# Patch-embedding weights packed by tap parity and loaded into their own buffer, with the constant pack, its load order and the dependent engine programs adjusted

A Trainium2 kernel in raw Bass, reviewed for correctness before it was run.

## The reference

~~~python
import numpy as np
import jax
import jax.numpy as jnp
def _softmax(x, axis=-1):
    return jax.nn.softmax(x, axis=axis)
def _gelu(x):
    return jax.nn.gelu(x, approximate=True)
def _silu(x):
    return jax.nn.silu(x)
def _sigmoid(x):
    return jax.nn.sigmoid(x)
def _layernorm(x, axis=-1, eps=1e-05):
    m = jnp.mean(x, axis=axis, keepdims=True)
    v = jnp.var(x, axis=axis, keepdims=True)
    return (x - m) / jnp.sqrt(v + eps)
def _scatter_add(tgt, idx, src, axis=0):
    return tgt.at[idx].add(src)
def _segment_sum(src, seg, n):
    return jax.ops.segment_sum(src, seg, n)
kernel_name = 'mk_vit_tower_d1_tok_img256_r4_731083'
def setup_inputs(seed: int=0):
    np.random.seed(seed)
    _w = jnp.asarray
    def _rec_inputs():
        import jax
        import jax.numpy as jnp
        _rk = jax.random.key(seed)
        x = -0.0003702 + 0.999946 * jax.random.normal(jax.random.fold_in(_rk, 1), (64, 1, 224, 224), jnp.float32)
        return x
    x = _rec_inputs()
    def _L0_tok_setup():
        import jax, jax.numpy as jnp
        import numpy as np
        PH, PW = (64, 25)
        SH, SW = (64, 12)
        def _unfold(x, ph, pw, sh, sw):
            B, C, H, W = x.shape
            nh = (H - ph) // sh + 1
            nw = (W - pw) // sw + 1
            rows = jnp.arange(nh)[:, None] * sh + jnp.arange(ph)[None, :]
            cols = jnp.arange(nw)[:, None] * sw + jnp.arange(pw)[None, :]
            p = x[:, :, rows, :]
            p = p[:, :, :, :, cols]
            p = jnp.transpose(p, (0, 2, 4, 1, 3, 5))
            return p.reshape(B, nh * nw, C * ph * pw)
        key = jax.random.key(seed)
        kx, kw = jax.random.split(key, 2)
        x = jax.random.normal(kx, (64, 1, 64, 1000), dtype=jnp.float32)
        in_dim = 1 * PH * PW
        weight = jax.random.normal(kw, (in_dim, 64), dtype=jnp.float32) / np.sqrt(in_dim).astype(np.float32)
        bias = jnp.zeros((64,), dtype=jnp.float32)
        return {'x': x, 'weight': weight, 'bias': bias}
    _L0_tok_all = _L0_tok_setup()
    _L0_tok_in = {k: v for k, v in _L0_tok_all.items() if k in ('weight', 'bias')}
    del _L0_tok_all
    def _L0_attn_setup():
        import jax, jax.numpy as jnp
        import numpy as np
        B, N, C, H = (4, 256, 64, 8)
        HD = C // H
        BN_EPS = 1e-05
        key = jax.random.key(seed)
        ks = jax.random.split(key, 6)
        def w(k, shape, sc=0.02):
            return jax.random.normal(k, shape, jnp.float32) * sc
        return {'x': jax.random.normal(ks[0], (B, N, C), jnp.float32), 'w_qkv': w(ks[1], (3 * C, C)), 'b_qkv': jnp.zeros((3 * C,), jnp.float32), 'w_proj': w(ks[2], (C, C)), 'b_proj': jnp.zeros((C,), jnp.float32), 'scale': jnp.float32(HD ** (-0.5)), 'riem_scale': jnp.float32(HD ** (-0.5)), 'grassman_scale': jnp.float32(HD ** (-0.5)), 'bn_gamma': jnp.ones((3 * H,), jnp.float32), 'bn_beta': jnp.zeros((3 * H,), jnp.float32), 'bn_mean': jnp.zeros((3 * H,), jnp.float32), 'bn_var': jnp.ones((3 * H,), jnp.float32), 'conv_w': w(ks[3], (H, 3 * H)), 'conv_b': jnp.zeros((H,), jnp.float32)}
    _L0_attn_all = _L0_attn_setup()
    _L0_attn_in = {k: v for k, v in _L0_attn_all.items() if k in ('w_qkv', 'b_qkv', 'w_proj', 'b_proj', 'scale', 'riem_scale', 'grassman_scale', 'bn_gamma', 'bn_beta', 'bn_mean', 'bn_var', 'conv_w', 'conv_b')}
    del _L0_attn_all
    def _L0_ffn_setup():
        import jax, jax.numpy as jnp
        import numpy as np
        E, D, H, TOP_K = (6, 64, 64, 2)
        ROUTER_H = D // 2
        key = jax.random.key(seed)
        ks = jax.random.split(key, 12)
        s = 1.0 / np.sqrt(D)
        sh = 1.0 / np.sqrt(H)
        sr = 1.0 / np.sqrt(ROUTER_H)
        return {'features': jax.random.normal(ks[0], (8, 1024, D), dtype=jnp.float32), 'router_w1': jax.random.uniform(ks[1], (D, ROUTER_H), jnp.float32, -s, s), 'router_b1': jnp.zeros((ROUTER_H,), jnp.float32), 'router_w2': jax.random.uniform(ks[2], (ROUTER_H, E), jnp.float32, -sr, sr), 'router_b2': jnp.zeros((E,), jnp.float32), 'expert_w1': jax.random.uniform(ks[3], (E, D, H), jnp.float32, -s, s), 'expert_b1': jnp.zeros((E, H), jnp.float32), 'expert_w2': jax.random.uniform(ks[4], (E, H, H), jnp.float32, -sh, sh), 'expert_b2': jnp.zeros((E, H), jnp.float32), 'expert_w3': jax.random.uniform(ks[5], (E, H, D), jnp.float32, -sh, sh), 'expert_b3': jnp.zeros((E, D), jnp.float32)}
    _L0_ffn_all = _L0_ffn_setup()
    _L0_ffn_in = {k: v for k, v in _L0_ffn_all.items() if k in ('router_w1', 'router_b1', 'router_w2', 'router_b2', 'expert_w1', 'expert_b1', 'expert_w2', 'expert_b2', 'expert_w3', 'expert_b3')}
    del _L0_ffn_all
    return {'x': x, 'L0_tok_weight': _L0_tok_in['weight'], 'L0_tok_bias': _L0_tok_in['bias'], 'L0_attn_w_qkv': _L0_attn_in['w_qkv'], 'L0_attn_b_qkv': _L0_attn_in['b_qkv'], 'L0_attn_w_proj': _L0_attn_in['w_proj'], 'L0_attn_b_proj': _L0_attn_in['b_proj'], 'L0_attn_scale': _L0_attn_in['scale'], 'L0_attn_riem_scale': _L0_attn_in['riem_scale'], 'L0_attn_grassman_scale': _L0_attn_in['grassman_scale'], 'L0_attn_bn_gamma': _L0_attn_in['bn_gamma'], 'L0_attn_bn_beta': _L0_attn_in['bn_beta'], 'L0_attn_bn_mean': _L0_attn_in['bn_mean'], 'L0_attn_bn_var': _L0_attn_in['bn_var'], 'L0_attn_conv_w': _L0_attn_in['conv_w'], 'L0_attn_conv_b': _L0_attn_in['conv_b'], 'L0_ffn_router_w1': _L0_ffn_in['router_w1'], 'L0_ffn_router_b1': _L0_ffn_in['router_b1'], 'L0_ffn_router_w2': _L0_ffn_in['router_w2'], 'L0_ffn_router_b2': _L0_ffn_in['router_b2'], 'L0_ffn_expert_w1': _L0_ffn_in['expert_w1'], 'L0_ffn_expert_b1': _L0_ffn_in['expert_b1'], 'L0_ffn_expert_w2': _L0_ffn_in['expert_w2'], 'L0_ffn_expert_b2': _L0_ffn_in['expert_b2'], 'L0_ffn_expert_w3': _L0_ffn_in['expert_w3'], 'L0_ffn_expert_b3': _L0_ffn_in['expert_b3']}
def reference(x, L0_tok_weight, L0_tok_bias, L0_attn_w_qkv, L0_attn_b_qkv, L0_attn_w_proj, L0_attn_b_proj, L0_attn_scale, L0_attn_riem_scale, L0_attn_grassman_scale, L0_attn_bn_gamma, L0_attn_bn_beta, L0_attn_bn_mean, L0_attn_bn_var, L0_attn_conv_w, L0_attn_conv_b, L0_ffn_router_w1, L0_ffn_router_b1, L0_ffn_router_w2, L0_ffn_router_b2, L0_ffn_expert_w1, L0_ffn_expert_b1, L0_ffn_expert_w2, L0_ffn_expert_b2, L0_ffn_expert_w3, L0_ffn_expert_b3):
    import jax
    import jax.numpy as jnp
    def _L0_tok_ref(x, weight, bias):
        import jax, jax.numpy as jnp
        import numpy as np
        PH, PW = (64, 25)
        SH, SW = (64, 12)
        def _unfold(x, ph, pw, sh, sw):
            B, C, H, W = x.shape
            nh = (H - ph) // sh + 1
            nw = (W - pw) // sw + 1
            rows = jnp.arange(nh)[:, None] * sh + jnp.arange(ph)[None, :]
            cols = jnp.arange(nw)[:, None] * sw + jnp.arange(pw)[None, :]
            p = x[:, :, rows, :]
            p = p[:, :, :, :, cols]
            p = jnp.transpose(p, (0, 2, 4, 1, 3, 5))
            return p.reshape(B, nh * nw, C * ph * pw)
        p = _unfold(x, PH, PW, SH, SW)
        return jax.nn.gelu(jnp.einsum('bnk,kd->bnd', p, weight) + bias, approximate=False)
    def _L0_attn_ref(x, w_qkv, b_qkv, w_proj, b_proj, scale, riem_scale, grassman_scale, bn_gamma, bn_beta, bn_mean, bn_var, conv_w, conv_b):
        import jax, jax.numpy as jnp
        import numpy as np
        B, N, C, H = (4, 256, 64, 8)
        HD = C // H
        BN_EPS = 1e-05
        b, n, c = x.shape
        h, hd = (H, c // H)
        qkv = (x @ w_qkv.T + b_qkv).reshape(b, n, 3, h, hd).transpose(2, 0, 3, 1, 4)
        q, k, v = (qkv[0], qkv[1], qkv[2])
        qgr, _ = jnp.linalg.qr(q)
        kgr, _ = jnp.linalg.qr(k)
        attn_grass = jnp.einsum('bhnd,bhmd->bhnm', qgr, kgr) ** 2 * grassman_scale
        dots = jnp.einsum('bhnd,bhmd->bhnm', q, k)
        attn_eucl = dots * scale
        attn_riem = dots ** 2 * riem_scale
        a = jnp.concatenate([attn_eucl, attn_riem, attn_grass], axis=1)
        inv = (bn_gamma * jax.lax.rsqrt(bn_var + BN_EPS))[:, None, None]
        a = (a - bn_mean[:, None, None]) * inv + bn_beta[:, None, None]
        a = jnp.einsum('oc,bcnm->bonm', conv_w, a) + conv_b[None, :, None, None]
        a = jax.nn.softmax(a, axis=-1)
        out = jnp.einsum('bhnm,bhmd->bhnd', a, v)
        out = out.transpose(0, 2, 1, 3).reshape(b, n, c)
        return out @ w_proj.T + b_proj
    def _L0_ffn_ref(features, router_w1, router_b1, router_w2, router_b2, expert_w1, expert_b1, expert_w2, expert_b2, expert_w3, expert_b3):
        import jax, jax.numpy as jnp
        import numpy as np
        E, D, H, TOP_K = (6, 64, 64, 2)
        ROUTER_H = D // 2
        rh = jax.nn.relu(features @ router_w1 + router_b1)
        expert_logits = jax.nn.softmax(rh @ router_w2 + router_b2, axis=-1)
        top_w, top_i = jax.lax.top_k(expert_logits, TOP_K)
        routing_weights = jax.nn.softmax(top_w, axis=-1)
        h1 = jax.nn.relu(jnp.einsum('bsd,edh->bseh', features, expert_w1) + expert_b1)
        h2 = jax.nn.relu(jnp.einsum('bseh,ehf->bsef', h1, expert_w2) + expert_b2)
        expert_out = jnp.einsum('bsef,efo->bseo', h2, expert_w3) + expert_b3
        sel = jnp.take_along_axis(expert_out, top_i[:, :, :, None], axis=2)
        combined = jnp.sum(sel * routing_weights[..., None], axis=2)
        return combined
    h = _L0_tok_ref(x, L0_tok_weight, L0_tok_bias)
    h = h + _L0_attn_ref(_layernorm(h, axis=-1), L0_attn_w_qkv, L0_attn_b_qkv, L0_attn_w_proj, L0_attn_b_proj, L0_attn_scale, L0_attn_riem_scale, L0_attn_grassman_scale, L0_attn_bn_gamma, L0_attn_bn_beta, L0_attn_bn_mean, L0_attn_bn_var, L0_attn_conv_w, L0_attn_conv_b)
    h = h + _L0_ffn_ref(_layernorm(h, axis=-1), L0_ffn_router_w1, L0_ffn_router_b1, L0_ffn_router_w2, L0_ffn_router_b2, L0_ffn_expert_w1, L0_ffn_expert_b1, L0_ffn_expert_w2, L0_ffn_expert_b2, L0_ffn_expert_w3, L0_ffn_expert_b3)
    return h
_drawn_inputs = setup_inputs
def setup_inputs(seed=0):
    import zlib
    import numpy as np
    out = dict(_drawn_inputs(seed))
    spreads = {'L0_tok_bias': (0.0, 0.1),
     'L0_attn_b_qkv': (0.0, 0.1),
     'L0_attn_b_proj': (0.0, 0.1),
     'L0_attn_bn_gamma': (1.0, 0.6),
     'L0_attn_bn_beta': (0.0, 0.8),
     'L0_attn_bn_mean': (0.0, 0.8),
     'L0_attn_bn_var': (1.0, 0.6),
     'L0_attn_conv_b': (0.0, 0.8),
     'L0_ffn_router_b1': (0.0, 0.1),
     'L0_ffn_router_b2': (0.0, 0.1),
     'L0_ffn_expert_b1': (0.0, 0.463),
     'L0_ffn_expert_b2': (0.0, 0.1),
     'L0_ffn_expert_b3': (0.0, 0.1)}
    factors = {'L0_attn_w_qkv': 4.177, 'L0_attn_conv_w': 8.0}
    for name, (base, spread) in spreads.items():
        noise = np.random.default_rng([zlib.crc32(name.encode()), seed]).standard_normal(out[name].shape)
        drawn = base * np.exp(spread * noise) if base else spread * noise
        out[name] = jnp.asarray(drawn.astype(out[name].dtype))
    for name, factor in factors.items():
        out[name] = (out[name] * factor).astype(out[name].dtype)
    return out
~~~

## The kernel before

This version passed the check below.

Parts that the change does not touch are left out, as marked.

~~~python
from contextlib import ExitStack
import concourse.bass as bass
from concourse import mybir
B, IMG = 64, 224
PH, PW, SH, SW = 64, 25, 64, 12
NH = (IMG - PH) // SH + 1
NW = (IMG - PW) // SW + 1
N = NH * NW
C, H = 64, 8
D = C // H
E, RH = 6, 32
EPS = 1e-5
PAIRS = B // 2
COLS = PAIRS * N
GROUPS = 4
GP = PAIRS // GROUPS
GN = GP * N
NC4 = 4
NI = 13
HI = H * NI
XW = SW * (NW - 1) + PW
SP = GP // 2
SN = SP * N
STEPS = 2 * GROUPS
STRIPS = SP * NH
PER = NW + 2
RAWS, ROWS = 3, 3
XG = STRIPS * PER * SW
HS = STRIPS // 2
EN = HS * NW
DVE_PHASES = (8, 8, 8, 8, 8, 8, 8, 4)
WO1 = 13
TT = 2 * N
T2 = PAIRS // 2
BP = PAIRS // 2
BT = T2 // 2
EW = 2 * E
ROUTE_LOGITS = 3
ROUTE_TOP = ROUTE_LOGITS + 3 + 3 * (E - 1) + 2
ROUTE_ALL = ROUTE_TOP + 9
def _columns():
    at, where = 0, {}
    for name, n in [("vec", 32), ("tok", PW * C),
                    ("ident", 128), ("eye64", 64), ("center", 128), ("avg2", 2), ("headmask", H), ("eye8", D * D),
                    ("wq", 128), ("wk", 128), ("wv_a", C), ("wv_b", C),
                    ("conv", 3 * HI), ("wproj", 128), ("wr1", 2 * RH), ("wr2", 2 * E), ("b3", 128), ("erow", EW),
                    ("w1", 3 * 128), ("w2", 3 * 128), ("w3", 3 * C)]:
        where[name] = (at, at + n)
        at += n
    return where, at
COL, NCOLS = _columns()
VEC = {n: i for i, n in enumerate(
    ["tok_bias", "bq", "bk", "bv", "bproj", "br1", "br2", "b1_0", "b1_1", "b1_2", "b2_0", "b2_1", "b2_2",
     "gamma_0", "gamma_1", "gamma_2", "beta_0", "beta_1", "beta_2", "mean_0", "mean_1", "mean_2",
     "var_0", "var_1", "var_2", "conv_b", "scale_0", "scale_1", "scale_2", "eps"])}
def vit_tower_kernel(nc, x, wpack, out):
    f32 = mybir.dt.float32
    f32r = mybir.dt.float32r
    ALU = mybir.AluOpType
    ACT = mybir.ActivationFunctionType
    AX = mybir.AxisListType.X
    ds = bass.ds
    with ExitStack() as ctx:
        def sb(name, shape, dtype=f32):
            return ctx.enter_context(nc.sbuf_tensor(name, shape, dtype))
        bank = [ctx.enter_context(nc.psum_tensor(f"bank{i}", [128, 512], f32)) for i in range(8)]
        W = sb("weights", [128, NCOLS])
        def w(name, rows=128):
            a, b = COL[name]
            return W[0:rows, a:b]
        def vec(name, rows=128, n=1):
            a = COL["vec"][0] + VEC[name]
            return W[0:rows, a:a + n]
        ident = w("ident")
        h_sb = sb("h", [128, COLS])
        q_sb = sb("q", [128, COLS + 4])
        k_sb = sb("k", [128, COLS])
        n_sb = sb("normed", [128, COLS])
        KBD = sb("kbd", [128, PAIRS * 4 * N])
        VBD = sb("vbd", [128, PAIRS * H * 2 * (D + 1)])
        xc = sb("centered", [128, 2 * GN])
        sq = sb("square", [128, 2 * GN])
        var_eps = sb("var_eps", [TT, 2 * GROUPS * 8])
        rstd = sb("rstd", [TT, 2 * GROUPS * 8])
        tokens_qk = sb("tokens_qk", [64, 2 * 4 * 128])
        grams = sb("grams", [128, D * H * 32])
        atop = sb("first_tokens", [128, D * 32])
        convw = sb("convw", [HI, 3 * HI])
        mixc = sb("mixc", [HI, 16])
        qbd = [sb(f"qbd{u}", [128, NC4 * HI]) for u in range(2)]
        on = [sb(f"heads{u}", [96, 128]) for u in range(2)]
        pr = [sb(f"probs{u}", [HI, NC4 * 128]) for u in range(2)]
        pixels_sb = [sb("pixels0", [128, RAWS * XG]), sb("pixels1", [128, ROWS * XG])]
        wt = sb("weights_t", [2 * EW, 2 * GN], f32r)
        erows = sb("erows", [2 * EW, EW * C], f32r)
        xhl = sb("x_parts", [128, 2 * 2 * GN], f32r)
        w1h, w1l = sb("w1_high", [128, 3 * 128], f32r), sb("w1_low", [128, 3 * 128], f32r)
        kbd = KBD[:, :].rearrange("p (a g k n) -> p a g k n", a=PAIRS, g=2, k=2)
        vbd = VBD[:, :].rearrange("p (a h g d) -> p a h g d", a=PAIRS, h=H, g=2)
        def raw(e):
            return pixels_sb[0][:, (e % RAWS) * XG:(e % RAWS + 1) * XG]
        def phases(e):
            return pixels_sb[1][:, (e % ROWS) * XG:(e % ROWS + 1) * XG].rearrange("p (u a j) -> p u a j", u=SW, a=STRIPS)
        at = [0]
        def part(b, n):
            a = at[0]
            at[0] += n
            assert at[0] <= (RAWS * XG, ROWS * XG)[b], at[0]
            return pixels_sb[b][:, a:a + n]
        qk_tok = [tokens_qk[0:N, u * 512:(u + 1) * 512] for u in range(2)]
        aug = part(0, 4 * D * 3 * D)
# ... lines 112 to 125 left out
        pts = [part(1, NC4 * HI) for _ in range(2)]
        rmax = [part(1, 8) for _ in range(2)]
        rmaxc = [part(1, 8) for _ in range(2)]
        rsum = [part(1, 16) for _ in range(2)]
        rh = part(1, 2 * GN)
        lg = part(1, 2 * GN)
        whl = part(1, T2 * 2 * EW)
        NR = 2 * E * BT
        rt = [part(1, NR) for _ in range(7)]
        r1 = [part(1, 2 * BT) for _ in range(4)]
        outt = [part(1, GN) for _ in range(2)]
        S = {n: ctx.enter_context(nc.semaphore(n)) for n in """
            w_embed w_taps w_rest pix0 pix1 pix2 pix3 pix4 pix5 pix6 pix7 sort_v sort_a raw_pads embed gelu_done prep prep_pow
            half_s xc_done sq_done cen_mm var_mm eps_s pow_s bc_mm xn_done
            zero_kbd zero_vbd zero_bdm pads
            q_mm k_mm q_done k_done kbd_k tok_tr v_mm qk_tok_done v_tok_done
            gram_mm gs_done atop_cp atop_mm g_mm aug_done elim pivots qr_pow lu linv_done sel_mm
            mstep z_mm bd_done kp_mm kp_done cvec_mm cvec
            qbd_ready dots sq3 mix rmax_s rmaxc_s sub_s exp_s tr_s pt_s av_s rsum_s on_s ot_s o_done
            proj_mm h_attn xc2_done sq2_done cen2_mm var2_mm eps2_s pow2_s bc2_mm xn2_done
            rh_mm rh_done lg_mm lg_done lt_mm route route_exp wt_mm wt_done
            erows_done w1h_done w1l_done x_high x_low l1 h1_done l2 h2_done spread scaled third outt_done out_tr tiles_out stored
            """.split()}
        def gram_rows(t):
            c = 4 * (t % BT)
            return grams[:, :].rearrange("p (d h a) -> p d h a", d=D, h=H)[:, :, :, c:c + 4]
        def gram_bank():
            return bank[7][:, 0:4 * C].rearrange("p (a h d) -> p d h a", a=4, h=H)
        block = ctx.enter_context(nc.Block())
        outf = out[:, :, :].rearrange("b n c -> (b n) c")
        def gcols(g):
            return slice(g * GN, (g + 1) * GN)
        def spread_bank(n, j):
            return bank[(4, 6, 7)[j] if n >= 4 else 4]
        def output_bank(g):
            return bank[0 if g == GROUPS - 1 else 5]
        def x_parts(g, half):
            a = (2 * (g % 2) + half) * GN
            return xhl[:, a:a + GN]
        def slot(buf, g):
            return buf[:, (g % 2) * GN:(g % 2 + 1) * GN]
        def to_phases(eng, copy, e, lo, hi, done):
            eng.wait_ge(S[f"pix{e}"], 16 * 6)
            eng.wait_ge(S["raw_pads"], 1)
            if e >= ROWS:
                eng.wait_ge(S["embed"], e - ROWS + 1)
            src = raw(e).rearrange("p (a j u) -> p u a j", a=STRIPS, j=PER)
            copy(phases(e)[:, lo:hi], src[:, lo:hi]).then_inc(S[done], 1)
        def norm_parts(buf, g, tag=""):
            a = (GROUPS * (tag == "2") + g) * 8
            return buf[:, a:a + 8]
        @block.sync
        def _(sp):
            t0 = COL["tok"][0]
            t1, b = t0 + WO1 * C, COL["tok"][1]
            sp.dma_start(W[:, 0:t1], wpack[:, 0:t1]).then_inc(S["w_embed"], 16)
            for e in range(STEPS):
                if e >= RAWS:
                    sp.wait_ge(S["sort_v"], e - RAWS + 1)
                    sp.wait_ge(S["sort_a"], e - RAWS + 1)
                dst = raw(e).rearrange("p (a c) -> p a c", a=STRIPS)
                for s in range(2):
                    b0 = s * PAIRS + e * SP
                    src = x[b0:b0 + SP, 0, 0:2 * SH, 0:XW].rearrange("b r c -> r b c")
                    sp.dma_start(dst[:, HS * s:HS * s + SP, 0:XW], src).then_inc(S[f"pix{e}"], 16)
                    for r in range(2):
                        src = x[b0 + 2 * r:b0 + 2 * r + 2, 0, 2 * SH:3 * SH, 0:XW].rearrange("b r c -> r b c")
                        sp.dma_start(dst[64 * r:64 * r + 64, HS * s + SP:HS * s + HS, 0:XW], src).then_inc(S[f"pix{e}"], 16)
                if e == 0:
                    sp.dma_start(W[:, t1:b], wpack[:, t1:b]).then_inc(S["w_taps"], 16)
                if e == 1:
                    sp.dma_start(W[:, b:NCOLS], wpack[:, b:NCOLS]).then_inc(S["w_rest"], 16)
            for g in range(GROUPS):
                sp.wait_ge(S["tiles_out"], g + 1)
                tiles = osb[0:TT, g * 4 * 2 * C:(g + 1) * 4 * 2 * C].rearrange("p (t h c) -> p h t c", h=2, c=C)
                for half in range(2):
                    r0 = half * COLS + g * GN
                    sp.dma_start(outf[r0:r0 + GN, :].rearrange("(t p) c -> p t c", p=TT),
                                 tiles[:, half]).then_inc(S["stored"], 16)
            sp.wait_ge(S["stored"], 16 * 2 * GROUPS)
        @block.gpsimd
        def _(pool):
            pool.memset(pixels_sb[0][:, :].rearrange("p (a c) -> p a c", c=PER * SW)[:, :, XW:], 0.0).then_inc(S["raw_pads"], 1)
            pool.memset(VBD[:, :], 0.0).then_inc(S["zero_vbd"], 1)
            for u in range(2):
# ... lines 211 to 249 left out
            pool.wait_ge(S["kbd_k"], GROUPS)
            pool.wait_ge(S["sort_v"], STEPS)
            pool.wait_ge(S["sort_a"], STEPS)
            pool.memset(bdm, 0.0).then_inc(S["zero_bdm"], 1)
            pool.wait_ge(S["zero_bdm"], 1)
# ... lines 255 to 257 left out
            pool.wait_ge(S["kbd_k"], 2 * GROUPS)
            pool.wait_ge(S["w_rest"], 16)
            for s in range(PAIRS):
                block_queries(s, s % 2, s >= 2)
# ... lines 262 to 269 left out
        def pairs(eng, step, lo, hi):
            assert (hi - lo) % 2 == 0 and lo % 2 == 0
            with eng.Fori(0, (hi - lo) // 2) as i:
                for u in range(2):
                    step(2 * i + (lo + u), u, True)
        @block.scalar
        def _(act):
# ... lines 277 to 281 left out
            def squares_ln2(g):
# ... lines 283 to 285 left out
                nc.scalar.activation(slot(sq, g), slot(xc, g), ACT.Square).then_inc(S["sq2_done"], 1)
            def center(g):
                if g >= 2:
                    act.wait_ge(S["xn_done"], g - 1)
                nc.scalar.activation(slot(xc, g), bank[2][:, 0:GN], ACT.Copy).then_inc(S["xc_done"], 1)
            def std_ln(g, var_bank, tag=""):
                act.wait_ge(S[f"var{tag}_mm"], g + 1)
                nc.scalar.activation(norm_parts(var_eps, g, tag), bank[var_bank][0:TT, 500:508], ACT.Sqrt,
                                     bias=vec("eps", TT)).then_inc(S[f"eps{tag}_s"], 1)
            def pivot_roots(b):
                act.wait_ge(S["pivots"], b + 1)
                nc.scalar.activation(small[:, 32:64], small[:, 0:32], ACT.Sqrt).then_inc(S["qr_pow"], 1)
            def act_copy(dst, src):
                return nc.scalar.activation(dst, src, ACT.Copy)
            def sort(e):
                to_phases(act, act_copy, e, DVE_PHASES[e], SW, "sort_a")
            def gelu(g):
                act.wait_ge(S["embed"], 2 * g + 2)
                for r in range(2):
                    src = bank[r][:, 0:2 * EN].rearrange("p (e a j) -> p e a j", e=2, j=NW)
                    dst = h_sb[:, gcols(g)].rearrange("p (e a i j) -> p e a i j", e=2, a=SP, i=NH)
                    nc.scalar.activation(dst[:, :, :, r, :], src[:, :, 0:SP, :], ACT.Gelu,
                                         bias=vec("tok_bias")).then_inc(S["gelu_done"], 1)
                    nc.scalar.activation(dst[:, :, 2 * r:2 * r + 2, 2, :], src[:, :, SP:HS, :], ACT.Gelu,
                                         bias=vec("tok_bias")).then_inc(S["gelu_done"], 1)
            def queries(g):
                act.wait_ge(S["q_mm"], g + 1)
                nc.scalar.activation(q_sb[:, gcols(g)], bank[4][:, 0:GN], ACT.Identity,
                                     bias=vec("bq")).then_inc(S["q_done"], 1)
            def keys(g):
                act.wait_ge(S["k_mm"], g + 1)
                nc.scalar.activation(k_sb[:, gcols(g)], bank[5][:, 0:GN], ACT.Identity,
                                     bias=vec("bk")).then_inc(S["k_done"], 1)
            def value_tokens(t):
                act.wait_ge(S["zero_vbd"], 3)
# ... lines 321 to 332 left out
                act.wait_ge(S["gram_mm"], t + 1)
                if t == BT:
                    act.wait_ge(S["g_mm"], 1)
                nc.scalar.activation(gram_rows(t), gram_bank(), ACT.Copy).then_inc(S["gs_done"], 1)
            def grass_keys(b):
                for g in (2 * b, 2 * b + 1):
                    act.wait_ge(S["kp_mm"], g + 1)
                    for half in range(2):
                        r = slice(64 * half, 64 * half + 64)
                        nc.scalar.activation(kbd[r, g * GP:(g + 1) * GP, half, 1, :],
                                             bank[2 + 4 * b + g % 2][r, 0:GN].rearrange("p (a n) -> p a n", n=N),
                                             ACT.Copy).then_inc(S["kp_done"], 1)
            act.wait_ge(S["w_embed"], 16)
            sort(0)
            sort(1)
            sort(2)
            act.wait_ge(S["w_rest"], 16)
            nc.scalar.activation(mixc[0:HI, 0:3], vec("var_0", HI, 3), ACT.Sqrt, bias=vec("eps", HI)).then_inc(S["prep_pow"], 1)
            gelu(0)
            sort(3)
            squares_ln(0)
            center(0)
            sort(4)
            std_ln(0, 3)
            queries(0)
            gelu(1)
            squares_ln(1)
            center(1)
            value_tokens(0)
            value_tokens(1)
# ... lines 363 to 365 left out
            queries(1)
            sort(5)
            for t in range(4, BT):
                value_tokens(t)
            sort(6)
            sort(7)
            gelu(2)
            squares_ln(2)
            center(2)
            std_ln(2, 3)
            pivot_roots(0)
# ... lines 377 to 384 left out
            squares_ln(3)
            center(3)
            qk_tokens(BT + 3)
            value_tokens(BT + 3)
# ... lines 389 to 417 left out
            def heads_out(s):
                act.wait_ge(S["ot_s"], s + 1)
                nc.scalar.activation(n_sb[:, ds(s * N, N)], bank[5][:, 0:N], ACT.Identity,
                                     bias=vec("bv")).then_inc(S["o_done"], 1)
            def step(s, u, steady=False):
                if steady or 2 <= s < PAIRS + 2:
# ... lines 424 to 435 left out
            def router_hidden(b):
                for g in (2 * b, 2 * b + 1):
                    act.wait_ge(S["rh_mm"], g + 1)
                    nc.scalar.activation(slot(rh, g)[0:2 * RH], bank[6 + g % 2][0:2 * RH, 0:GN], ACT.Relu,
                                         bias=vec("br1", 2 * RH)).then_inc(S["rh_done"], 1)
            def router_logits(b):
                for g in (2 * b, 2 * b + 1):
# ... lines 443 to 445 left out
                    nc.scalar.activation(slot(lg, g)[0:2 * E], bank[6 + g % 2][0:2 * E, 0:GN], ACT.Identity,
                                         bias=vec("br2", 2 * E)).then_inc(S["lg_done"], 1)
            def router_exp(b, k):
                act.wait_ge(S["route"], b * ROUTE_ALL + (ROUTE_LOGITS, ROUTE_TOP)[k])
# ... lines 450 to 457 left out
            def expert_part(n, j):
                if j < 3:
# ... lines 460 to 463 left out
                    nc.scalar.activation(h1[m % 2], bank[m % 2][:, 0:GN], ACT.Relu,
                                         bias=vec(f"b1_{j}")).then_inc(S["h1_done"], 1)
                if j >= 1:
                    m = 3 * n + j - 1
# ... lines 468 to 470 left out
                    nc.scalar.activation(h2[n % 4][:, (j - 1) * GN:j * GN], bank[2 + m % 2][:, 0:GN], ACT.Relu,
                                         bias=vec(f"b2_{j - 1}")).then_inc(S["h2_done"], 1)
            def tiles_out(g):
                act.wait_ge(S["out_tr"], g + 1)
# ... lines 475 to 533 left out
        def _(dve):
            count = {}
            def link(ins, name):
                count[name] = count.get(name, 0) + 1
                ins.then_inc(S[name], 1)
                dve.wait_ge(S[name], count[name])
            def sort(e):
                to_phases(dve, nc.vector.tensor_copy, e, 0, DVE_PHASES[e], "sort_v")
            def center2(g):
# ... lines 543 to 558 left out
            def keys(g):
                dve.wait_ge(S["k_mm"], g + 1)
                nc.vector.tensor_scalar(k_sb[:, gcols(g)], bank[5][:, 0:GN], vec("bk"), None, ALU.add).then_inc(S["k_done"], 1)
            def qk_tokens(t):
                dve.wait_ge(S["tok_tr"], t + 1)
# ... lines 564 to 569 left out
            A = aug.rearrange("p (h d c) -> p h d c", h=4, d=D)
# ... lines 571 to 577 left out
            def qr_load(b):
                if b == 0:
                    dve.wait_ge(S["w_rest"], 16)
                    dve.wait_ge(S["sort_v"], STEPS)
                    dve.wait_ge(S["sort_a"], STEPS)
                nc.vector.tensor_copy(A[:, :, :, 2 * D:3 * D],
                                      w("eye8").rearrange("p (d c) -> p d c", d=D).unsqueeze(1)
# ... lines 585 to 633 left out
            def q_times_k(b):
# ... lines 635 to 637 left out
                J = D // 2
# ... lines 639 to 669 left out
            sort(2)
            dve.wait_ge(S["w_rest"], 16)
            dve.wait_ge(S["prep_pow"], 1)
            link(nc.vector.reciprocal(mixc[0:HI, 3:6], mixc[0:HI, 0:3]), "prep")
            link(nc.vector.tensor_tensor(mixc[0:HI, 6:9], mixc[0:HI, 3:6], vec("gamma_0", HI, 3), ALU.mult), "prep")
# ... lines 675 to 682 left out
            dve.wait_ge(S["cvec_mm"], 1)
            nc.vector.tensor_tensor(mixc[0:HI, 15:16], bank[7][0:HI, 508:509], vec("conv_b", HI), ALU.add).then_inc(S["cvec"], 1)
            variance_eps(0, 3)
            sort(4)
# ... lines 687 to 917 left out
        def _(pe):
            def embed(e, between={}):
                g = e // 2
                for u in range(PW):
                    for f in between.get(u, ()):
                        f()
                    if u == 0:
                        pe.wait_ge(S["sort_v"], e + 1)
                        if e % 2 == 0 and g >= 1:
                            pe.wait_ge(S["gelu_done"], 4 * g)
                    if u == DVE_PHASES[e]:
                        pe.wait_ge(S["sort_a"], e + 1)
                    if e == 0 and u == WO1:
                        pe.wait_ge(S["w_taps"], 16)
                    j = u // SW
                    for r in range(2):
                        rr = slice(64 * r, 64 * r + 64)
                        for s in range(2):
                            last = nc.tensor.matmul(bank[r][64 * s:64 * s + 64, (e % 2) * EN:(e % 2 + 1) * EN],
                                                    w("tok")[rr, u * C:(u + 1) * C],
                                                    phases(e)[rr, u % SW, HS * s:HS * s + HS, j:j + NW],
                                                    start=(u == 0), stop=(u == PW - 1))
                last.then_inc(S["embed"], 1)
            def center(g, center_bank, src, tag=""):
                nc.tensor.matmul(bank[center_bank][:, 0:GN], w("center"), src[:, gcols(g)],
                                 start=True, stop=True).then_inc(S[f"cen{tag}_mm"], 1)
            def variance(g, var_bank, tag=""):
                for t in range(4):
                    last = nc.tensor.matmul(bank[var_bank][0:TT, 500 + 2 * t:502 + 2 * t], slot(sq, g)[:, t * TT:(t + 1) * TT],
                                            w("avg2"), start=True, stop=True)
                last.then_inc(S[f"var{tag}_mm"], 1)
            def broadcast(g, bc_bank, tag=""):
                pe.wait_ge(S[f"pow{tag}_s"], g + 1)
                for t in range(4):
                    for half in range(2):
                        r = norm_parts(rstd, g, tag)[:, 2 * t + half:2 * t + half + 1].to_broadcast([TT, C])
                        last = nc.tensor.matmul(bank[bc_bank][64 * half:64 * half + 64, t * TT:(t + 1) * TT], r,
                                                ident[0:TT, 0:TT], start=True, stop=True)
                last.then_inc(S[f"bc{tag}_mm"], 1)
            def center1(g):
                pe.wait_ge(S["gelu_done"], 4 * (g + 1))
                if g >= 1:
                    pe.wait_ge(S["xc_done"], g)
                    pe.wait_ge(S["sq_done"], g)
                if g == 2:
                    pe.wait_ge(S["aug_done"], 2)
                center(g, 2, h_sb)
            def variance1(g):
                pe.wait_ge(S["sq_done"], g + 1)
# ... lines 967 to 973 left out
            def q_and_k(g):
                pe.wait_ge(S["xn_done"], g + 1)
                if g >= 1:
                    pe.wait_ge(S["qk_tok_done"], 4 * g)
                nc.tensor.matmul(bank[4][:, 0:GN], w("wq"), n_sb[:, gcols(g)], start=True, stop=True).then_inc(S["q_mm"], 1)
                nc.tensor.matmul(bank[5][:, 0:GN], w("wk"), n_sb[:, gcols(g)], start=True, stop=True).then_inc(S["k_mm"], 1)
            def tokens(t):
                pe.wait_ge(S["q_done"], t // 4 + 1)
# ... lines 982 to 1021 left out
            def gram_blocks(b):
# ... lines 1023 to 1025 left out
                for n in range(D):
                    for hh in range(4):
                        for i in range(4):
                            h = 4 * (i % 2) + hh
                            last = nc.tensor.matmul(bank[3 + 4 * b][32 * i:32 * i + 32, n * 32 + hh * D:n * 32 + (hh + 1) * D],
                                                    grams[:, (n * H + h) * 32:(n * H + h + 1) * 32],
                                                    ident[:, 32 * i + hh * D:32 * i + (hh + 1) * D], start=True, stop=True)
                last.then_inc(S["g_mm"], 1)
            def select_q_and_k(b):
# ... lines 1035 to 1038 left out
                for k in range(2):
                    for jh in range(2):
                        last = nc.tensor.matmul(bank[2 + 4 * b][64 * jh:64 * jh + 64, k * 128:(k + 1) * 128], ident[:, k:128:2],
                                                li[:, :, jh * 32:(jh + 1) * 32], start=True, stop=True)
                last.then_inc(S["sel_mm"], 1)
            def m_to_columns(b):
                pe.wait_ge(S["mstep"], (D // 2 + 3) * (b + 1))
                for c in range(D):
                    for i in range(4):
                        last = nc.tensor.matmul(bank[3 + 4 * b][32 * i:32 * i + 32, c * BP:(c + 1) * BP], mmat[:, c * 32:(c + 1) * 32],
                                                w("eye64")[:, BP * i:BP * (i + 1)], start=True, stop=True)
                last.then_inc(S["z_mm"], 1)
            def grass_keys(b):
                for g in (2 * b, 2 * b + 1):
                    pe.wait_ge(S["bd_done"], 4 * b + 2 * (g % 2) + 2)
                    if g % 2 == 1:
                        pe.wait_ge(S["bd_done"], 4 * b + 4)
                    for a in range(GP):
                        p = g * GP + a
                        i = (g % 2) * GP + a
                        for half in range(2):
                            last = nc.tensor.matmul(bank[2 + 4 * b + g % 2][64 * half:64 * half + 64, a * N:(a + 1) * N],
                                                    bdm[:, i * 128 + 64 * half:i * 128 + 64 * half + 64],
                                                    k_sb[:, p * N:(p + 1) * N], start=True, stop=True)
                    last.then_inc(S["kp_mm"], 1)
            pe.wait_ge(S["w_embed"], 16)
            for _ in range(4):
                nc.tensor.matmul(bank[7][:, 0:GN], w("tok")[:, 0:128], w("tok")[:, 0:GN], start=True, stop=True)
            def at(f, *args):
                return lambda: f(*args)
            def cvec():
                pe.wait_ge(S["prep"], 8)
                for k in range(3):
                    last = nc.tensor.matmul(bank[7][0:HI, 508:509], w("conv", HI)[:, k * HI:(k + 1) * HI], mixc[0:HI, k:k + 1],
                                            start=(k == 0), stop=(k == 2))
                last.then_inc(S["cvec_mm"], 1)
            embed(0)
            embed(1)
            pe.wait_ge(S["w_rest"], 16)
            embed(2, {10: [at(center1, 0)], 22: [cvec]})
            embed(3, {0: [at(variance1, 0)], 9: [at(broadcast1, 0)], 18: [at(q_and_k, 0)]})
            embed(4, {8: [at(center1, 1), at(tokens, 0)], 10: [at(tokens, 1), at(gram, 0)], 12: [at(variance1, 1)],
                      14: [at(tokens, 2), at(gram, 1)], 16: [at(broadcast1, 1)], 17: [at(tokens, 3), at(gram, 2)],
                      20: [at(q_and_k, 1)], 22: [at(gram, 3)]})
            embed(5, {3: [at(tokens, 4)], 8: [at(tokens, 5), at(gram, 4)], 13: [at(tokens, 6), at(gram, 5)],
                      18: [at(tokens, 7), at(gram, 6)], 23: [at(gram, 7), at(first_rows, 0)]})
            embed(6, {2: [at(gram_blocks, 0)], 12: [at(center1, 2)], 20: [at(variance1, 2)]})
            embed(7, {3: [at(broadcast1, 2)], 9: [at(q_and_k, 2)], 17: [at(tokens, 8)], 21: [at(tokens, 9), at(gram, 8)]})
            tokens(10)
            gram(9)
# ... lines 1089 to 1107 left out
            pe.wait_ge(S["v_tok_done"], 2 * T2)
            pe.wait_ge(S["gelu_done"], 4 * GROUPS)
            def all_dots(s, u, wait):
                pe.wait_ge(S["qbd_ready"], s + 1)
# ... lines 1112 to 1147 left out
            def out_transposes(s, u, wait):
                pe.wait_ge(S["on_s"], s + 1)
                if wait:
                    pe.wait_ge(S["o_done"], s)
                nc.tensor.transpose(bank[5][:, 0:96], on[u][:, :], ident[0:96, 0:96]).then_inc(S["ot_s"], 1)
            def step(s, u, steady=False):
                if steady or s < PAIRS:
# ... lines 1155 to 1163 left out
            def project(b):
                pe.wait_ge(S["o_done"], (b + 1) * BP)
                for g in (2 * b, 2 * b + 1):
                    if b == 1:
                        pe.wait_ge(S["wt_done"], 2)
                    nc.tensor.matmul(bank[6 + g % 2][:, 0:GN], w("wproj"), n_sb[:, gcols(g)],
                                     start=True, stop=True).then_inc(S["proj_mm"], 1)
            def center2(b):
                pe.wait_ge(S["h_attn"], 2 * b + 2)
# ... lines 1173 to 1182 left out
            def router_hidden(b):
                for g in (2 * b, 2 * b + 1):
                    pe.wait_ge(S["xn2_done"], g + 1)
                    nc.tensor.matmul(bank[6 + g % 2][0:2 * RH, 0:GN], w("wr1"), q_sb[:, gcols(g)],
                                     start=True, stop=True).then_inc(S["rh_mm"], 1)
            def router_logits(b):
                for g in (2 * b, 2 * b + 1):
                    pe.wait_ge(S["rh_done"], g + 1)
                    nc.tensor.matmul(bank[6 + g % 2][0:2 * E, 0:GN], w("wr2", 2 * RH), slot(rh, g)[0:2 * RH],
                                     start=True, stop=True).then_inc(S["lg_mm"], 1)
            def router_transposes(b):
                pe.wait_ge(S["lg_done"], 2 * b + 2)
# ... lines 1195 to 1206 left out
            def expert_part(n, j):
# ... lines 1208 to 1219 left out
                if j >= 1:
# ... lines 1221 to 1224 left out
                    nc.tensor.matmul(bank[2 + m % 2][:, 0:GN], w("w2")[:, (j - 1) * 128:j * 128], h1[m % 2],
                                     start=True, stop=True).then_inc(S["l2"], 1)
            def spread(n, j):
                g, half = divmod(n, 2)
# ... lines 1229 to 1237 left out
                col = (E * half + 2 * j) * C
                nc.tensor.matmul(spread_bank(n, j)[:, 0:GN], erows[:, col:col + 128], slot(wt, g), start=True, stop=True).then_inc(S["spread"], 1)
            def third_layer(g, j):
                if j == 0:
# ... lines 1242 to 1282 left out
            for n in range(1, 8):
                for j in range(4):
                    expert_part(n, j)
                    if n <= 3 and j >= 1:
                        spread(n, j - 1)
                    elif n >= 6 and j >= 1:
                        spread(n - 2, j - 1)
                    if n in (2, 4) and j >= 1:
                        third_layer(n // 2 - 1, j - 1)
                    elif n in (3, 5) and j == 0:
                        output_tiles(n // 2 - 1)
                    if (n, j) in between:
# ... lines 1295 to 1298 left out
                third_layer(2, j)
                spread(7, j)
            third_layer(3, 0)
            output_tiles(2)
            third_layer(3, 1)
            third_layer(3, 2)
            output_tiles(3)
def _pack(np, f):
    P = np.zeros((128, NCOLS), np.float32)
    def at(name):
        a, b = COL[name]
        return P[:, a:b]
    tok = f["L0_tok_weight"].reshape(PH, PW * C)
    at("tok")[:] = np.concatenate([tok, tok])
    V = at("vec")
    def rep(a, times):
        return np.concatenate([a] * times)
    bqkv = f["L0_attn_b_qkv"]
    V[:, VEC["tok_bias"]] = rep(f["L0_tok_bias"], 2)
    for i, n in enumerate(("bq", "bk", "bv")):
        V[:, VEC[n]] = rep(bqkv[i * C:(i + 1) * C], 2)
    V[:, VEC["bproj"]] = rep(f["L0_attn_b_proj"], 2)
    V[0:2 * RH, VEC["br1"]] = rep(f["L0_ffn_router_b1"], 2)
    V[0:2 * E, VEC["br2"]] = rep(f["L0_ffn_router_b2"], 2)
    for j in range(3):
        V[:, VEC[f"b1_{j}"]] = f["L0_ffn_expert_b1"][2 * j:2 * j + 2].reshape(-1)
        V[:, VEC[f"b2_{j}"]] = f["L0_ffn_expert_b2"][2 * j:2 * j + 2].reshape(-1)
    for k in range(3):
        for src, n in (("gamma", "gamma"), ("beta", "beta"), ("mean", "mean"), ("var", "var")):
            V[0:HI, VEC[f"{n}_{k}"]] = np.repeat(f[f"L0_attn_bn_{src}"][k * H:(k + 1) * H], NI)
        V[:, VEC[f"scale_{k}"]] = f[("L0_attn_scale", "L0_attn_riem_scale", "L0_attn_grassman_scale")[k]]
    V[0:HI, VEC["conv_b"]] = np.repeat(f["L0_attn_conv_b"], NI)
    V[:, VEC["eps"]] = EPS
    at("ident")[:] = np.eye(128)
    at("eye64")[0:64] = np.eye(64)
    at("eye64")[64:128] = np.eye(64)
    for half in range(2):
        s = slice(64 * half, 64 * half + 64)
        at("center")[s, s] = np.eye(64) - 1.0 / 64
        at("avg2")[s, half] = 1.0 / 64
        for h in range(H):
            at("headmask")[64 * half + D * h:64 * half + D * h + D, h] = 1.0
        at("wq")[s, s] = f["L0_attn_w_qkv"][0:C].T
        at("wk")[s, s] = f["L0_attn_w_qkv"][C:2 * C].T
        at(("wv_a", "wv_b")[half])[s, :] = f["L0_attn_w_qkv"][2 * C:].T
        at("wproj")[s, s] = f["L0_attn_w_proj"].T
        at("wr1")[s, RH * half:RH * half + RH] = f["L0_ffn_router_w1"]
        at("wr2")[RH * half:RH * half + RH, E * half:E * half + E] = f["L0_ffn_router_w2"]
        for part in range(2):
            r = EW * part + E * half
            at("b3")[r:r + E, s] = f["L0_ffn_expert_b3"]
            at("erow")[r:r + E, E * half:E * half + E] = np.eye(E)
        for e in range(E):
            c0 = (e // 2) * 128 + 64 * (e % 2)
            at("w1")[s, c0:c0 + 64] = f["L0_ffn_expert_w1"][e]
    for e in range(E):
# ... lines 1355 to 1357 left out
        at("w3")[r:r + 64, (e // 2) * C:(e // 2 + 1) * C] = f["L0_ffn_expert_w3"][e]
    at("eye8")[:] = np.eye(D).reshape(-1)
    for k in range(3):
        for i in range(NI):
            rows = at("conv")[i:HI:NI]
            rows[:, k * HI + i:(k + 1) * HI:NI] = f["L0_attn_conv_w"][:, k * H:(k + 1) * H].T
    return P
def kernel(**inputs):
    import numpy as _np
# ... lines 1367 to 1372 left out
    x = nc.dram_tensor("in_x_dram", (B, 1, IMG, IMG), f32, kind="ExternalInput").ap()
    wp = nc.dram_tensor("in_w_dram", (128, NCOLS), f32, kind="ExternalInput").ap()
    out = nc.dram_tensor("out_0_dram", (B, N, C), f32, kind="ExternalOutput").ap()
    vit_tower_kernel(nc, x, wp, out)
    r = _run(nc, [arrays], core_ids=[0])
    return r.results[0]["out_0_dram"]
~~~

## The change

The tap weights used to be packed twice in DRAM, as two identical 64-row halves. They are now packed once, even taps in rows 0–63 and odd taps in rows 64–127. Four DMAs expand them into a `taps` buffer that serves both row halves of the array. All other constants arrive later in a single load counted by `w_rest`, so `w_taps` disappears and the engines wait on `w_embed` and `w_rest` alone. The variance matmul takes its two averaging columns out of a 128-wide `avg` block with a strided slice.

~~~diff
--- before.py
+++ after.py
@@ -28,9 +28,10 @@
 XG = STRIPS * PER * SW
 HS = STRIPS // 2
 EN = HS * NW
 DVE_PHASES = (8, 8, 8, 8, 8, 8, 8, 4)
-WO1 = 13
+WO = (PW + 1) // 2
+TOK = WO * C
 TT = 2 * N
 T2 = PAIRS // 2
 BP = PAIRS // 2
 BT = T2 // 2
@@ -39,10 +40,10 @@
 ROUTE_TOP = ROUTE_LOGITS + 3 + 3 * (E - 1) + 2
 ROUTE_ALL = ROUTE_TOP + 9
 def _columns():
     at, where = 0, {}
-    for name, n in [("vec", 32), ("tok", PW * C),
-                    ("ident", 128), ("eye64", 64), ("center", 128), ("avg2", 2), ("headmask", H), ("eye8", D * D),
+    for name, n in [("tok", TOK), ("vec", 32),
+                    ("ident", 128), ("eye64", 64), ("center", 128), ("avg", 128), ("headmask", H), ("eye8", D * D),
                     ("wq", 128), ("wk", 128), ("wv_a", C), ("wv_b", C),
                     ("conv", 3 * HI), ("wproj", 128), ("wr1", 2 * RH), ("wr2", 2 * E), ("b3", 128), ("erow", EW),
                     ("w1", 3 * 128), ("w2", 3 * 128), ("w3", 3 * C)]:
         where[name] = (at, at + n)
@@ -63,14 +64,18 @@
     with ExitStack() as ctx:
         def sb(name, shape, dtype=f32):
             return ctx.enter_context(nc.sbuf_tensor(name, shape, dtype))
         bank = [ctx.enter_context(nc.psum_tensor(f"bank{i}", [128, 512], f32)) for i in range(8)]
-        W = sb("weights", [128, NCOLS])
+        W = sb("weights", [128, NCOLS - TOK])
+        taps = sb("taps", [128, 2 * TOK])
         def w(name, rows=128):
             a, b = COL[name]
-            return W[0:rows, a:b]
+            return W[0:rows, a - TOK:b - TOK]
+        def tap(u, r):
+            a = (u % 2) * TOK + (u // 2) * C
+            return taps[64 * r:64 * r + 64, a:a + C]
         def vec(name, rows=128, n=1):
-            a = COL["vec"][0] + VEC[name]
+            a = COL["vec"][0] - TOK + VEC[name]
             return W[0:rows, a:a + n]
         ident = w("ident")
         h_sb = sb("h", [128, COLS])
         q_sb = sb("q", [128, COLS + 4])
@@ -134,9 +139,9 @@
         rt = [part(1, NR) for _ in range(7)]
         r1 = [part(1, 2 * BT) for _ in range(4)]
         outt = [part(1, GN) for _ in range(2)]
         S = {n: ctx.enter_context(nc.semaphore(n)) for n in """
-            w_embed w_taps w_rest pix0 pix1 pix2 pix3 pix4 pix5 pix6 pix7 sort_v sort_a raw_pads embed gelu_done prep prep_pow
+            w_embed w_rest pix0 pix1 pix2 pix3 pix4 pix5 pix6 pix7 sort_v sort_a raw_pads embed gelu_done prep prep_pow
             half_s xc_done sq_done cen_mm var_mm eps_s pow_s bc_mm xn_done
             zero_kbd zero_vbd zero_bdm pads
             q_mm k_mm q_done k_done kbd_k tok_tr v_mm qk_tok_done v_tok_done
             gram_mm gs_done atop_cp atop_mm g_mm aug_done elim pivots qr_pow lu linv_done sel_mm
@@ -175,11 +180,12 @@
             a = (GROUPS * (tag == "2") + g) * 8
             return buf[:, a:a + 8]
         @block.sync
         def _(sp):
-            t0 = COL["tok"][0]
-            t1, b = t0 + WO1 * C, COL["tok"][1]
-            sp.dma_start(W[:, 0:t1], wpack[:, 0:t1]).then_inc(S["w_embed"], 16)
+            for par in range(2):
+                for r in range(2):
+                    sp.dma_start(taps[64 * r:64 * r + 64, par * TOK:(par + 1) * TOK],
+                                 wpack[64 * par:64 * par + 64, 0:TOK]).then_inc(S["w_embed"], 16)
             for e in range(STEPS):
                 if e >= RAWS:
                     sp.wait_ge(S["sort_v"], e - RAWS + 1)
                     sp.wait_ge(S["sort_a"], e - RAWS + 1)
@@ -190,12 +196,10 @@
                     sp.dma_start(dst[:, HS * s:HS * s + SP, 0:XW], src).then_inc(S[f"pix{e}"], 16)
                     for r in range(2):
                         src = x[b0 + 2 * r:b0 + 2 * r + 2, 0, 2 * SH:3 * SH, 0:XW].rearrange("b r c -> r b c")
                         sp.dma_start(dst[64 * r:64 * r + 64, HS * s + SP:HS * s + HS, 0:XW], src).then_inc(S[f"pix{e}"], 16)
-                if e == 0:
-                    sp.dma_start(W[:, t1:b], wpack[:, t1:b]).then_inc(S["w_taps"], 16)
                 if e == 1:
-                    sp.dma_start(W[:, b:NCOLS], wpack[:, b:NCOLS]).then_inc(S["w_rest"], 16)
+                    sp.dma_start(W[:, :], wpack[:, TOK:NCOLS]).then_inc(S["w_rest"], 16)
             for g in range(GROUPS):
                 sp.wait_ge(S["tiles_out"], g + 1)
                 tiles = osb[0:TT, g * 4 * 2 * C:(g + 1) * 4 * 2 * C].rearrange("p (t h c) -> p h t c", h=2, c=C)
                 for half in range(2):
@@ -299,8 +303,9 @@
                 return nc.scalar.activation(dst, src, ACT.Copy)
             def sort(e):
                 to_phases(act, act_copy, e, DVE_PHASES[e], SW, "sort_a")
             def gelu(g):
+                act.wait_ge(S["w_rest"], 16)
                 act.wait_ge(S["embed"], 2 * g + 2)
                 for r in range(2):
                     src = bank[r][:, 0:2 * EN].rearrange("p (e a j) -> p e a j", e=2, j=NW)
                     dst = h_sb[:, gcols(g)].rearrange("p (e a i j) -> p e a i j", e=2, a=SP, i=NH)
@@ -341,10 +346,9 @@
                         r = slice(64 * half, 64 * half + 64)
                         nc.scalar.activation(kbd[r, g * GP:(g + 1) * GP, half, 1, :],
                                              bank[2 + 4 * b + g % 2][r, 0:GN].rearrange("p (a n) -> p a n", n=N),
                                              ACT.Copy).then_inc(S["kp_done"], 1)
-            act.wait_ge(S["w_embed"], 16)
-            sort(0)
+                        sort(0)
             sort(1)
             sort(2)
             act.wait_ge(S["w_rest"], 16)
             nc.scalar.activation(mixc[0:HI, 0:3], vec("var_0", HI, 3), ACT.Sqrt, bias=vec("eps", HI)).then_inc(S["prep_pow"], 1)
@@ -926,16 +930,14 @@
                         if e % 2 == 0 and g >= 1:
                             pe.wait_ge(S["gelu_done"], 4 * g)
                     if u == DVE_PHASES[e]:
                         pe.wait_ge(S["sort_a"], e + 1)
-                    if e == 0 and u == WO1:
-                        pe.wait_ge(S["w_taps"], 16)
                     j = u // SW
                     for r in range(2):
                         rr = slice(64 * r, 64 * r + 64)
                         for s in range(2):
                             last = nc.tensor.matmul(bank[r][64 * s:64 * s + 64, (e % 2) * EN:(e % 2 + 1) * EN],
-                                                    w("tok")[rr, u * C:(u + 1) * C],
+                                                    tap(u, r),
                                                     phases(e)[rr, u % SW, HS * s:HS * s + HS, j:j + NW],
                                                     start=(u == 0), stop=(u == PW - 1))
                 last.then_inc(S["embed"], 1)
             def center(g, center_bank, src, tag=""):
@@ -943,9 +945,9 @@
                                  start=True, stop=True).then_inc(S[f"cen{tag}_mm"], 1)
             def variance(g, var_bank, tag=""):
                 for t in range(4):
                     last = nc.tensor.matmul(bank[var_bank][0:TT, 500 + 2 * t:502 + 2 * t], slot(sq, g)[:, t * TT:(t + 1) * TT],
-                                            w("avg2"), start=True, stop=True)
+                                            w("avg")[:, 0:128:64], start=True, stop=True)
                 last.then_inc(S[f"var{tag}_mm"], 1)
             def broadcast(g, bc_bank, tag=""):
                 pe.wait_ge(S[f"pow{tag}_s"], g + 1)
                 for t in range(4):
@@ -1060,11 +1062,11 @@
                             last = nc.tensor.matmul(bank[2 + 4 * b + g % 2][64 * half:64 * half + 64, a * N:(a + 1) * N],
                                                     bdm[:, i * 128 + 64 * half:i * 128 + 64 * half + 64],
                                                     k_sb[:, p * N:(p + 1) * N], start=True, stop=True)
                     last.then_inc(S["kp_mm"], 1)
-            pe.wait_ge(S["w_embed"], 16)
+            pe.wait_ge(S["w_embed"], 16 * 4)
             for _ in range(4):
-                nc.tensor.matmul(bank[7][:, 0:GN], w("tok")[:, 0:128], w("tok")[:, 0:GN], start=True, stop=True)
+                nc.tensor.matmul(bank[7][:, 0:GN], taps[:, 0:128], taps[:, 0:GN], start=True, stop=True)
             def at(f, *args):
                 return lambda: f(*args)
             def cvec():
                 pe.wait_ge(S["prep"], 8)
@@ -1307,10 +1309,14 @@
     P = np.zeros((128, NCOLS), np.float32)
     def at(name):
         a, b = COL[name]
         return P[:, a:b]
-    tok = f["L0_tok_weight"].reshape(PH, PW * C)
-    at("tok")[:] = np.concatenate([tok, tok])
+    tok = f["L0_tok_weight"].reshape(PH, PW, C)
+    ta = at("tok").reshape(128, WO, C)
+    for w in range(PW):
+        v, par = divmod(w, 2)
+        ta[64 * par:64 * par + 64, v] = tok[:, w]
+    at("tok")[:] = ta.reshape(128, -1)
     V = at("vec")
     def rep(a, times):
         return np.concatenate([a] * times)
     bqkv = f["L0_attn_b_qkv"]
@@ -1334,9 +1340,9 @@
     at("eye64")[64:128] = np.eye(64)
     for half in range(2):
         s = slice(64 * half, 64 * half + 64)
         at("center")[s, s] = np.eye(64) - 1.0 / 64
-        at("avg2")[s, half] = 1.0 / 64
+        at("avg")[s, s] = 1.0 / 64
         for h in range(H):
             at("headmask")[64 * half + D * h:64 * half + D * h + D, h] = 1.0
         at("wq")[s, s] = f["L0_attn_w_qkv"][0:C].T
         at("wk")[s, s] = f["L0_attn_w_qkv"][C:2 * C].T
~~~

## The check

The check is the build for the chip, then a run in the instruction-level simulator with its race detector on. The run must end, and the outputs must be finite and agree with the reference within bounds. The ways it can end:

A. it passes
B. a data race: two accesses to the same memory (SBUF, PSUM or DRAM) that nothing orders, a PSUM bank conflict among them
C. a semaphore race: a wait that different increments can meet, or an increment or clear that is not ordered with a wait and can change what the wait sees
D. deadlock or hang: instructions wait on each other for ever, whether the build finds the cycle, the simulator stops, or the run times out
E. NaN or inf turns up in an output or on the way
F. wrong values: finite, but they differ from the reference by more than the check allows
G. a read of memory that was never written or still holds another tile's data, or an access out of bounds
H. the build refuses the kernel: no space, an operand or instruction that the hardware rules do not allow, or a check of the builder such as low-precision accumulation
I. the chip stops the program with an error

## The review, before the run

**Least trusted place: the start of the scalar program.** The diff removes `act.wait_ge(S["w_embed"], 16)`, and `sort(0)` reappears twelve spaces deeper. That depth is the body of `for half in range(2):` inside scalar `grass_keys`. The text is legal Python, so the builder raises nothing. The straight-line scalar program now opens with `sort(1)`, `sort(2)`, and `sort(0)` is emitted only when `grass_keys` runs, once per `g` and `half`.

**Effect on phases(0).** `DVE_PHASES[0]` is 8, so VectorE fills `phases(0)[:, 0:8]` and ScalarE should fill `[:, 8:12]`. Nothing else writes that part of `pixels_sb[1]` this early; the `part(1, ...)` tiles are used much later.

PE's `embed(0)` waits for `sort_a >= 1` at `u == 8`. The wait is met by `sort(1)`, whose increment is now the first. Taps 8–11 then read `phases(0)[rr, u % SW, ...]`, which no instruction has written. The simulator holds NaN there; if the read is let through, banks 0 and 1 accumulate NaN and `gelu(0)` would carry it into `h_sb`.

**Effect on the counts.** Every `sort_a` threshold is now met one sort late.
- `embed(1)` needs 2, given by `sort(2)`. `embed(2)` needs 3, given by `sort(3)`. `embed(3)` needs 4, given by `sort(4)`.
- `embed(4)` needs 5 at `u == 8`, and the fifth increment is `sort(5)`.
- ScalarE reaches `sort(5)` only after `queries(1)`, which waits for `q_mm >= 2`.
- PE issues `q_and_k(1)` at `u == 20` of `embed(4)`, behind its own `sort_a` wait.
- The two engines therefore block each other for good, if the run gets that far. The unwritten read comes four embeds earlier.

**Races on the raw and phase slots.** The late counts only make waits stricter. Raw slot 0 is refilled after `sort_v >= 1` and `sort_a >= 1`, and ScalarE no longer reads it early. `sort(3)` overwrites slot 0 of the phases after `embed >= 1`. No unordered pair appears before the faults above.

**Checked and found safe**
- Tap layout: packing puts tap `w` at rows `64*par`, block `w // 2`. The DMAs copy that half to both row halves at column `par*TOK`. `tap(u, r)` reads `(u % 2)*TOK + (u // 2)*C`, which agrees. The missing 26th tap is zero in `P`, so the DMAs define all of `taps`.
- `w_embed`: four DMAs of 16 make 64, and PE waits `16 * 4`. The warm-up reads `taps[:, 0:408]`, inside 1664 columns.
- Columns: `tok` is first in `COL`, so subtracting `TOK` in `w` and `vec` matches `wpack[:, TOK:NCOLS]` landing in `W[:, :]`.
- Bias: `tok_bias` now arrives with `w_rest`, and `gelu` gained that wait. The DVE and PE code shown also waits on `w_rest` before using other constants.
- `avg`: columns 0 and 64 are exactly the old `avg2` columns, and the matmul still writes two columns per tile.
- Dropping the scalar `w_embed` wait is harmless in itself, because `sort` reads only pixels.
- Space: the change adds 190 fp32 columns, or 760 bytes per partition. The visible buffers total about 199 KB, below the roughly 208 KiB that the Trainium skill's SBUF page gives as usable.

**Which failure shows first.** The earliest illegal event is PE's read of the unwritten `phases(0)[:, 8:12]`. It may be reported as a NaN on the way. If the simulator lets NaN pass through the engines, the `sort_a` cycle at `embed(4)` stops the run before any output is compared.

Chances: A 1%, B 3%, C 2%, D 32%, E 23%, F 1%, G 36%, H 1%, I 1%.

Forecast: G

## The result

The version read memory that it had not written, or went out of bounds.

~~~text
RuntimeError: Attempt to read data for sbuf tensor pixels1 (id: 30) accessed memory that's uninitialized
~~~

## The repair

A later version passed the same check. Against the failing version:

~~~diff
--- before.py
+++ after.py
@@ -341,19 +341,19 @@
                 nc.scalar.activation(gram_rows(t), gram_bank(), ACT.Copy).then_inc(S["gs_done"], 1)
             def grass_keys(b):
                 for g in (2 * b, 2 * b + 1):
                     act.wait_ge(S["kp_mm"], g + 1)
                     for half in range(2):
                         r = slice(64 * half, 64 * half + 64)
                         nc.scalar.activation(kbd[r, g * GP:(g + 1) * GP, half, 1, :],
                                              bank[2 + 4 * b + g % 2][r, 0:GN].rearrange("p (a n) -> p a n", n=N),
                                              ACT.Copy).then_inc(S["kp_done"], 1)
-                        sort(0)
+            sort(0)
             sort(1)
             sort(2)
             act.wait_ge(S["w_rest"], 16)
             nc.scalar.activation(mixc[0:HI, 0:3], vec("var_0", HI, 3), ACT.Sqrt, bias=vec("eps", HI)).then_inc(S["prep_pow"], 1)
             gelu(0)
             sort(3)
             squares_ln(0)
             center(0)
             sort(4)
~~~

## Why

**The fault.** The diff takes two lines from the start of the scalar program, `act.wait_ge(S["w_embed"], 16)` and `sort(0)`. It puts `sort(0)` back deeper, inside `for half in range(2):` of the scalar `grass_keys`. Python accepts this: the call is legal in that loop body, and `sort` is a name of the enclosing scalar program. The straight-line scalar program now opens with `sort(1)`.

**From that line to the message.** `phases(e)` is a slot of `pixels_sb[1]`, the tensor named `pixels1`. With STRIPS = 12, PER = 19 and SW = 12, XG is 2736, so `phases(0)` is columns 0 to 2735.

- VectorE's `sort(0)` copies `[:, 0:8]`, because `DVE_PHASES[0]` is 8. That fills columns 0 to 1823.
- ScalarE's `sort(0)` should copy `[:, 8:12]`, columns 1824 to 2735. It is no longer issued at the start.
- ScalarE's `sort(1)` writes `phases(1)` and makes the first increment of `sort_a`.
- PE in `embed(0)` waits at `u == 8` with `pe.wait_ge(S["sort_a"], e + 1)`, that is for 1. The increment of `sort(1)` meets it.
- The matmuls of tap 8 then read `phases(e)[rr, u % SW, ...]` from column 1824 on. Nothing has written there.

The semaphore counts sorts and cannot tell which step was sorted, so the wait passes on the wrong event. The tool reports a read of `pixels1` that "accessed memory that's uninitialized".

**What would have followed, not run.** In code order PE waits for `sort_a >= 5` at `u == 8` of `embed(4)` and issues `q_and_k(1)` only at `u == 20`. ScalarE has four sorts before `queries(1)`, namely 1 to 4, and `sort(5)` after it. `queries(1)` waits for `q_mm >= 2`, which `q_and_k(1)` supplies. PE would wait for ScalarE's fifth sort, and ScalarE, at `queries(1)` at the latest, for PE. Had `grass_keys` been reached, each pass of its inner loop would also have issued `sort(0)` and raised `sort_a` further.

**The repair.** It is one line: `sort(0)` moves back to the indentation of `sort(1)`. Columns 1824 to 2735 are then written before the first increment of `sort_a`, and that increment again means step 0. The count at each `embed(e)` fits again, which also removes the cycle above and the repeated sorts. This is a cure, since the missing write is restored and no check is weakened.

**Lines unrelated to the fault.** The repair does not bring back the scalar wait on `w_embed`, and the repaired version passed, so dropping that wait does no harm. `sort` reads only pixels, and `gelu` now waits on `w_rest` for its bias. The `taps` buffer, the four DMAs, the wait of `16 * 4`, the `avg` slice and the new column order also stand unchanged in the passing version.

**Not settled.** The message names the tensor but not the instruction or the columns. That the reader is PE at tap 8 of `embed(0)` follows from tracing the code. The later deadlock was never reached.

## On a chip

It would do harm on a chip too, though this was not run there: by the code, PE would multiply taps 8 to 11 and 20 to 23 of the first step with whatever bytes lie in SBUF, and the `sort_a` cycle at `embed(4)` would then stall the kernel. The Trainium skill, in "Debugging Trainium Hangs", lists unsatisfiable semaphore waits among the causes of kernel hangs; the rest is read from the code.

## The review in hindsight

The review was right, in cause and in letter. The deciding step was to read the depth of the re-added line: "`sort(0)` reappears twelve spaces deeper". From there it asked which increment now meets `sort_a >= 1`, answered "The wait is met by `sort(1)`", and found columns that nothing had written.

Its ordering of the symptoms also held. It placed the unwritten read four embeds before the deadlock and chose by what comes first in time. It left open whether the simulator reports the read itself or a NaN; the message shows that the read itself is refused.

It also separated the dropped `w_embed` wait from the misplaced call and judged the wait harmless, which the repaired version bears out.

## What to carry to other kernels

In a large change, compare the indentation of every re-added line with that of its neighbours: a call that slides into the body of the function above can still build, and disappears from the program where it was needed. When a producer call goes missing or moves, recount its semaphore. A plain count can be met by the next producer's increment, so the consumer may pass its wait and read the slot nobody filled, while later thresholds are met one increment late and may close a cycle.
